# A change to a kernel

A Trainium2 kernel in Tile for eight cores. Each change is traced through the code before it is run; then its result is given, and at the end why.

## The inputs

From the reference program:

~~~python
kernel_name = 'mk_adaln_d2_jaxref_r8_e86b7f'
~~~

The reference program's inputs, by name, type and shape, before any split over the cores:

~~~text
L0_attn_x: bfloat16 [8, 1024, 128]
L0_attn_Wq: bfloat16 [512, 128]
L0_attn_Wk: bfloat16 [512, 128]
L0_attn_Wv: bfloat16 [1024, 128]
L0_ffn_w_q: bfloat16 [128, 2048]
L0_ffn_bn_gamma: bfloat16 [2048]
L0_ffn_bn_beta: bfloat16 [2048]
L0_ffn_keys: bfloat16 [8, 32, 2, 128]
L0_ffn_down_embed: bfloat16 [1024, 128]
L0_ffn_up_embed: bfloat16 [1024, 128]
L0_c: bfloat16 [8, 128]
L0_wmod: bfloat16 [128, 768]
L1_attn_W_qkva: bfloat16 [384, 128]
L1_attn_gamma: bfloat16 [128]
L1_ffn_W_r: bfloat16 [128, 128]
L1_ffn_W_k: bfloat16 [128, 128]
L1_ffn_W_v: bfloat16 [128, 128]
L1_ffn_mu_r: bfloat16 [128]
L1_ffn_mu_k: bfloat16 [128]
L1_c: bfloat16 [8, 128]
L1_wmod: bfloat16 [128, 768]
~~~

## The kernel

This version passes the check below.

~~~python
import concourse.bass as bass
import concourse.tile as tile
from concourse import mybir
from concourse.masks import make_identity
FT = mybir.ActivationFunctionType
OP = mybir.AluOpType
AX = mybir.AxisListType
ET = mybir.EngineType
f32 = mybir.dt.float32
bf16 = mybir.dt.bfloat16
f16 = mybir.dt.float16
i32 = mybir.dt.int32
PSUM = bass.MemoryType.PSUM
ALL = [list(range(8))]
LN_EXP = "natural_log_exp_and_others"
def input_shard_spec():
    core = ("core_a", "core_b", "hbm")
    return {
        "L0_attn_x": (core, None, None),
        "L0_c": (core, None),
        "L1_c": (core, None),
    }
def kernel(tc: tile.TileContext, ins: dict, outs: list) -> None:
    nc = tc.nc
    V, S, G, P = nc.vector, nc.scalar, nc.gpsimd, nc.tensor
    out = outs[0]
    with (
        tc.tile_pool(name="const", bufs=1) as cp,
        tc.tile_pool(name="work", bufs=2) as wp,
        tc.tile_pool(name="psA", bufs=2, space=PSUM) as psA,
        tc.tile_pool(name="psB", bufs=1, space=PSUM) as psB,
        tc.tile_pool(name="psC", bufs=3, space=PSUM) as psC,
    ):
        def T(shape, dt, name, tag=None):
            return cp.tile(shape, dt, name=name, tag=tag or name)
        def W(shape, dt, name, bufs=2):
            return wp.tile(shape, dt, name=name, bufs=bufs)
        def A(shape=(128, 1024), dt=f32):
            return psA.tile(list(shape), dt, name="pA")
        def B(shape=(128, 512), dt=f32):
            return psB.tile(list(shape), dt, name="pB")
        def C(shape=(128, 512), dt=f32):
            return psC.tile(list(shape), dt, name="pC")
        turn = [0]
        def BC(shape=(128, 512), dt=f32):
            turn[0] += 1
            return (B, C)[turn[0] % 2](shape, dt)
        def load(name, shape, src, eng):
            t = T(shape, bf16, name)
            eng.dma_start(out=t[:], in_=src)
            return t
        def flat(ap):
            return ap.rearrange("p a b -> p (a b)")
        def mid(ap, shape):
            return ap.unsqueeze(1).to_broadcast(shape)
        sy, sc_, gp = nc.sync, nc.scalar, nc.gpsimd
        x = load("x", [128, 8, 128], ins["L0_attn_x"][0].rearrange("(c p u) d -> p c u d", p=128, u=2), sy)
        c0 = load("c0", [128, 1], ins["L0_c"].rearrange("a k -> k a"), sc_)
        wm0 = load("wm0", [128, 768], ins["L0_wmod"][:, :], sc_)
        wq = load("wq", [128, 4, 128], ins["L0_attn_Wq"].rearrange("(g p) d -> p g d", p=128), sy)
        wk = load("wk", [128, 4, 128], ins["L0_attn_Wk"].rearrange("(g p) d -> p g d", p=128), sy)
        wv = load("wv", [128, 8, 128], ins["L0_attn_Wv"].rearrange("(g p) d -> p g d", p=128), sc_)
        S.preload_act_table_set(LN_EXP)
        ident = T([128, 128], bf16, "ident")
        make_identity(nc, ident[:])
        fq = load("fq", [128, 2048], ins["L0_ffn_w_q"][:, :], sy)
        dn = load("dn", [128, 8, 128], ins["L0_ffn_down_embed"].rearrange("(c p) d -> p c d", p=128), sy)
        keys = load("keys", [32, 8, 2, 128], ins["L0_ffn_keys"].rearrange("h k s d -> k h s d"), sy)
        gam = load("gam", [128, 16], ins["L0_ffn_bn_gamma"].rearrange("(c p) -> p c", p=128), sy)
        bet = load("bet", [128, 16], ins["L0_ffn_bn_beta"].rearrange("(c p) -> p c", p=128), sy)
        iotx = T([128, 16, 32], i32, "iotx")
        G.iota(iotx[:], pattern=[[0, 16], [1, 32]], base=0, channel_multiplier=0)
        up = T([128, 32, 128], bf16, "up")
        for k in range(4):
            gp.dma_start(out=up[k * 32:(k + 1) * 32], in_=ins["L0_ffn_up_embed"].rearrange("(i j) d -> j i d", j=32))
        c1 = load("c1", [128, 1], ins["L1_c"].rearrange("a k -> k a"), sy)
        wm1 = load("wm1", [128, 768], ins["L1_wmod"][:, :], sy)
        wa = load("wa", [128, 3, 128], ins["L1_attn_W_qkva"].rearrange("(c p) d -> p c d", p=128), sy)
        gm1 = load("gm1", [128, 1], ins["L1_attn_gamma"].rearrange("(p a) -> p a", a=1), sy)
        wst = T([128, 3, 128], bf16, "wst")
        for k, n in enumerate(("L1_ffn_W_r", "L1_ffn_W_k", "L1_ffn_W_v")):
            sy.dma_start(out=wst[:, k, :], in_=ins[n][:, :])
        mur = load("mur", [128, 1], ins["L1_ffn_mu_r"].rearrange("(p a) -> p a", a=1), sy)
        muk = load("muk", [128, 1], ins["L1_ffn_mu_k"].rearrange("(p a) -> p a", a=1), sy)
        eps = T([128, 1], f32, "eps")
        V.memset(eps[:], 1e-5)
        half20 = T([128, 1], f32, "half20")
        V.memset(half20[:], 6.931471805599453)
        one1 = T([128, 1], f32, "one1")
        V.memset(one1[:], 1.0)
        c43 = T([128, 1], f32, "c43")
        V.memset(c43[:], 43.0)
        def rsqrt(dst, v, n):
            y, a = W([128, n], f32, "rs_y"), W([128, n], f32, "rs_a")
            V.tensor_scalar(y[:].bitcast(i32), v.bitcast(i32), -0.5, float(0x5F3759DF), OP.mult, OP.add)
            for k in range(3):
                V.tensor_tensor(a[:], y[:], y[:], OP.mult)
                V.scalar_tensor_tensor(a[:], a[:], -0.5, v, OP.mult, OP.mult)
                V.scalar_tensor_tensor(dst if k == 2 else y[:], a[:], 1.5, y[:], OP.add, OP.mult)
        def ln_coef(src, t0, n):
            st, mv = W([128, n, 6], f32, "ln_st"), W([128, n, 2], f32, "ln_mv")
            rs, nb = W([128, n], f32, "ln_rs"), W([128, n], f32, "ln_nb")
            for t in range(n):
                V.bn_stats(st[:, t, :], src[:, t0 + t, :])
                V.bn_aggr(mv[:, t, :], st[:, t, :])
            S.activation(rs[:], mv[:, :, 1], FT.Ln, bias=eps[:])
            S.activation(rs[:], rs[:], FT.Exp, scale=-0.5)
            V.scalar_tensor_tensor(nb[:], mv[:, :, 0], -1.0, rs[:], OP.mult, OP.mult)
            return rs, nb
        def normalize(dst, src, t0, n, rs, nb, on_act):
            for t in range(n):
                if on_act(t):
                    S.activation(dst[:, t0 + t, :], src[:, t0 + t, :], FT.Identity, bias=nb[:, t:t + 1], scale=rs[:, t:t + 1])
                else:
                    V.tensor_scalar(dst[:, t0 + t, :], src[:, t0 + t, :], rs[:, t:t + 1], nb[:, t:t + 1], OP.mult, OP.add)
        def vcopy(d, s):
            V.tensor_copy(d, s)
        def scopy(d, s):
            S.copy(d, s)
        def mod_columns(c, wm, name, E):
            cf, sg = W([128, 1], f32, "cf"), W([128, 1], f32, "sg")
            E.tensor_copy(cf[:], c[:])
            S.activation(sg[:], cf[:], FT.Exp, scale=-1.0)
            E.tensor_scalar(sg[:], sg[:], 1.0, None, OP.add)
            V.reciprocal(sg[:], sg[:])
            rep = T([128, 128], bf16, name + "r", "mrep")
            E.tensor_tensor(sg[:], sg[:], cf[:], OP.mult)
            E.tensor_copy(rep[:], sg[:].to_broadcast([128, 128]))
            pc, mc = BC(), T([128, 6], f32, name + "c")
            for k in range(6):
                P.matmul(pc[:, k:k + 1], wm[:, k * 128:(k + 1) * 128], rep[:, 0:1], start=True, stop=True)
            (vcopy if E is V else scopy)(mc[:], pc[:, 0:6])
            E.tensor_scalar(mc[:, 1:5:3], mc[:, 1:5:3], 1.0, None, OP.add)
            clamp(E, mc[:, 2:6:3], 2)
            return rep, mc
        def clamp(E, g, n):
            lo, hi = W([128, 128], f32, "cl_lo"), W([128, 128], f32, "cl_hi")
            E.tensor_scalar(lo[:, :n], g, -0.25, None, OP.min)
            E.tensor_scalar(hi[:, :n], g, 0.25, None, OP.max)
            E.tensor_tensor(hi[:, :n], hi[:, :n], lo[:, :n], OP.subtract)
            E.tensor_scalar(g, g, 0.0, None, OP.is_ge)
            E.tensor_tensor(hi[:, :n], g, hi[:, :n], OP.mult)
            E.tensor_tensor(g, hi[:, :n], lo[:, :n], OP.add)
        def mod_rows(rep, wm, blocks, name):
            pb = BC()
            for i, k in enumerate(blocks):
                P.matmul(pb[:, i * 128:(i + 1) * 128], rep[:], wm[:, k * 128:(k + 1) * 128], start=True, stop=True)
            n = len(blocks)
            mf, mb = T([128, n, 128], f32, name + "f", "mrowf"), T([128, n, 128], bf16, name + "b")
            S.copy(flat(mf[:]), pb[:, 0:n * 128])
            for i, k in enumerate(blocks):
                if k in (1, 4):
                    G.tensor_scalar(mf[:, i, :], mf[:, i, :], 1.0, None, OP.add)
                if k in (2, 5):
                    clamp(G, mf[:, i, :], 128)
            G.tensor_copy(flat(mb[:]), flat(mf[:]))
            return mb
        def fold(mc, k, name):
            L = T([128, 128], bf16, name)
            V.tensor_scalar(L[:], ident[:], mc[:, k:k + 1], None, OP.mult)
            V.tensor_scalar(L[0:1, :], L[0:1, :], mc[0:1, k:k + 1], None, OP.subtract)
            V.tensor_copy(L[:, 0:1], mc[:, k - 1:k])
            return L
        def transpose4(pool, dst, src, t0, n, evac):
            pt = pool((128, 512), src.dtype)
            for t in range(n):
                P.transpose(pt[:, t * 128:(t + 1) * 128], src[:, t0 + t, :], ident[:])
            evac(flat(dst[:, t0:t0 + n, :]), pt[:, 0:n * 128])
        def product(dst, terms, evac):
            pa = BC()
            for o, l, m in terms:
                P.matmul(pa[:, o:o + m.shape[-1]], l, m, start=True, stop=True)
            evac(dst, pa[:])
        rep0, mc0 = mod_columns(c0, wm0, "m0", V)
        xh, h1T = T([128, 8, 128], bf16, "xh"), T([128, 8, 128], bf16, "h1T", "hs")
        wqT, wkT = T([128, 4, 128], bf16, "wqT", "rlu"), T([128, 4, 128], bf16, "wkT", "ka")
        transpose4(C, wqT, wq, 0, 4, scopy)
        transpose4(C, wkT, wk, 0, 4, scopy)
        for t0 in (0, 4):
            rs, nb = ln_coef(x, t0, 4)
            normalize(xh, x, t0, 4, rs, nb, lambda t: t % 2 == 1)
            transpose4(B, h1T, xh, t0, 4, lambda d, s: V.tensor_scalar(d, s, mc0[:, 1:2], mc0[:, 0:1], OP.mult, OP.add))
        V.memset(xh[:, :, 0:1], 1.0)
        h1f = flat(h1T[:])
        QT, KT = T([128, 4, 1024], bf16, "QT"), T([128, 4, 1024], bf16, "KT")
        def project(w, dst, g, q, evac, pool):
            pq = pool()
            P.matmul(pq[:], w[:, g, :], h1f[:, q * 512:(q + 1) * 512], start=True, stop=True)
            evac(dst[:, g, q * 512:(q + 1) * 512], pq[:])
        project(wkT, KT, 0, 0, vcopy, C)
        project(wqT, QT, 0, 0, scopy, C)
        project(wkT, KT, 0, 1, vcopy, C)
        La = fold(mc0, 1, "La")
        dga = T([128, 128], bf16, "dga")
        V.tensor_scalar(dga[:], ident[:], mc0[:, 2:3], None, OP.mult)
        tw = T([128, 8, 128], bf16, "tw", "xn")
        wvx = T([128, 8, 129], bf16, "wvx")
        V.memset(wvx[:, :, 128:129], 0.0)
        V.memset(wvx[0:1, :, 128:129], 1.0)
        def project2(w, dst, g, q):
            product(dst[:, g, q * 512:(q + 1) * 512], [(0, w[:, g, :], h1f[:, q * 512:(q + 1) * 512])], vcopy)
        def value_weights_a(h0):
            product(flat(tw[:, h0:h0 + 4, :]), [(h * 128, wv[:, h0 + h, :], dga[:]) for h in range(4)], vcopy)
        def value_weights_b(h0):
            product(wvx[:, h0:h0 + 4, 0:128], [(0, La[:], flat(tw[:, h0:h0 + 4, :]))], lambda d, p: vcopy(d, p.rearrange("p (a b) -> p a b", a=4)))
        Lt = fold(mc0, 4, "Lt")
        fx, fxT = T([128, 2048], bf16, "fx"), T([128, 16, 128], bf16, "fxT")
        dnT, dnx = T([128, 8, 128], bf16, "dnT", "o1"), T([128, 1024], bf16, "dnx")
        kT = T([128, 16, 32], bf16, "kT")
        def prep_fx(k):
            product(fx[:, k * 512:(k + 1) * 512], [(0, Lt[:], fq[:, k * 512:(k + 1) * 512])], scopy)
        def prep_fxT(k0):
            product(flat(fxT[:, k0:k0 + 4, :]), [(k * 128, fq[:, (k0 + k) * 128:(k0 + k + 1) * 128], Lt[:]) for k in range(4)], scopy)
        def prep_dnx(k):
            product(dnx[:, k * 512:(k + 1) * 512], [(0, Lt[:], flat(dnT[:])[:, k * 512:(k + 1) * 512])], scopy)
        def prep_kT(s):
            pk = BC((128, 512), bf16)
            for h in range(8):
                P.transpose(pk[:, h * 32:(h + 1) * 32], keys[:, h, s, :], ident[0:32, 0:32])
            V.tensor_copy(kT[:, s * 8:(s + 1) * 8, :], pk[:, 0:256].rearrange("p (a b) -> p a b", a=8))
        late = {}
        def prep_gb():
            late["gb"] = mod_rows(rep0, wm0, (5,), "m0")
        def prep_up(k):
            G.tensor_tensor(up[:, k * 4:(k + 1) * 4, :], up[:, k * 4:(k + 1) * 4, :], mid(late["gb"][:, 0, :], [128, 4, 128]), OP.mult)
        def prep_l1_cols():
            late["rep1"], late["mc1"] = mod_columns(c1, wm1, "m1", G)
        def prep_l1_rows():
            late["mb1"] = mod_rows(late["rep1"], wm1, (0, 1, 5), "m1")
        waT, wT = T([128, 3, 128], bf16, "waT"), T([128, 3, 128], bf16, "wT")
        wsc, wvg = T([128, 4, 128], bf16, "wsc"), T([128, 128], bf16, "wvg")
        def prep_wa():
            gs = T([128, 1], f32, "gs")
            G.tensor_scalar(gs[:], gm1[:], float(128 ** 0.5), None, OP.mult)
            transpose4(BC, waT, wa, 0, 3, lambda d, s: S.activation(d, s, FT.Copy, scale=gs[:]))
        def prep_wT():
            transpose4(BC, wT, wst, 0, 3, scopy)
            mus = T([128, 4], f32, "mus")
            G.tensor_copy(mus[:, 0:1], mur[:])
            G.tensor_copy(mus[:, 2:3], muk[:])
            G.tensor_scalar(mus[:, 1:2], mur[:], -1.0, 1.0, OP.mult, OP.add)
            G.tensor_scalar(mus[:, 3:4], muk[:], -1.0, 1.0, OP.mult, OP.add)
            for k in range(4):
                G.tensor_scalar(wsc[:, k, :], wT[:, k // 2, :], mus[:, k:k + 1], None, OP.mult)
            G.tensor_tensor(wvg[:], wT[:, 2, :], late["mb1"][:, 2, :], OP.mult)
        iot = T([128, 32, 128], f16, "iot")
        def prep_iota(k):
            G.tensor_copy(iot[:, k * 8:(k + 1) * 8, :], iotx[:, 0, k * 8:(k + 1) * 8].unsqueeze(2).to_broadcast([128, 8, 128]))
        x2 = T([128, 8, 128], f32, "x2")
        xh2, xT = T([128, 8, 128], bf16, "xh2"), T([128, 8, 128], bf16, "xT")
        def ln2(c, last):
            rs, nb = ln_coef(x2, 2 * c, 2)
            if last:
                normalize(xh2, x2, 2 * c, 2, rs, nb, lambda t: t == 1)
            else:
                for t in range(2):
                    G.tensor_scalar(xh2[:, 2 * c + t, :], x2[:, 2 * c + t, :], rs[:, t:t + 1], nb[:, t:t + 1], OP.mult, OP.add)
            (V if last else G).memset(xh2[:, 2 * c:2 * c + 2, 0:1], 1.0)
        def out_proj(ot, c, g, r):
            py = B()
            for k in range(2):
                P.matmul(py[:, k * 129:k * 129 + 129], ot[:, r, k * 128:(k + 1) * 128], wvx[:, 2 * g + r, :], start=True, stop=True)
            rl = W([128, 2], f32, "rl", 4)
            V.reciprocal(rl[:], py[:, 128:258:129])
            y, ts = W([128, 2, 128], f32, "y", 3), slice(2 * c, 2 * c + 2)
            V.tensor_tensor(y[:], py[:, 0:258].rearrange("p (a b) -> p a b", a=2)[:, :, 0:128], rl[:].unsqueeze(2).to_broadcast([128, 2, 128]), OP.mult)
            base = x if g == 0 and r == 0 else x2
            (V if c == 3 and g >= 2 else G).tensor_tensor(x2[:, ts, :], y[:], base[:, ts, :], OP.add)
        def pj(w, d, g, q):
            return lambda: project2(w, d, g, q)
        fill = {1: [pj(wkT, KT, 1, 1), lambda: value_weights_a(0)], 3: [pj(wkT, KT, 2, 0), lambda: value_weights_b(0)],
                5: [pj(wkT, KT, 2, 1), pj(wqT, QT, 3, 0)], 7: [pj(wkT, KT, 3, 0), pj(wkT, KT, 3, 1)],
                9: [lambda: value_weights_a(4), pj(wqT, QT, 0, 1)], 11: [lambda: value_weights_b(4), pj(wqT, QT, 1, 1)],
                13: [pj(wqT, QT, 2, 1), pj(wqT, QT, 3, 1)], 15: [prep_gb]}
        pool_fill = {}
        for k in range(8):
            pool_fill[16 + 4 * k] = lambda k=k: prep_up(k)
        for k in range(4):
            pool_fill[18 + 4 * k] = lambda k=k: prep_iota(k)
        units = [(c, g, j) for c in range(4) for g in range(4) for j in range(4)]
        scs = {}
        def scores(n):
            c, g, j = units[n]
            sc = A((128, 2, 2, 256))
            for k in range(2):
                for r in range(2):
                    h, o = slice(r * 64, r * 64 + 64), (2 * j + k) * 128
                    P.matmul(sc[:, r, k, :], KT[h, g, o:o + 128], QT[h, g, c * 256:(c + 1) * 256], start=True, stop=True)
            scs[n] = sc
        proj = []
        with tc.manual_schedule(engines={ET.PE}):
            project(wkT, KT, 1, 0, vcopy, C)
            project(wqT, QT, 1, 0, scopy, C)
            project(wqT, QT, 2, 0, vcopy, C)
            scores(0)
            scores(1)
            for n, (c, g, j) in enumerate(units):
                if j == 0:
                    acc = [C() for _ in range(2)]
                pe = W([128, 2, 2, 256], bf16, "gt", 3)
                ex = S.activation(pe[:].rearrange("p a b c -> p (a b c)"), scs.pop(n)[:].rearrange("p a b c -> p (a b c)"), FT.Exp)
                if n + 2 < len(units):
                    scores(n + 2)
                if j in (0, 2) and proj:
                    for f in proj.pop(0):
                        f()
                for f in fill.pop(n, ()):
                    f()
                if n in pool_fill:
                    with tc.issue_after(ex.ins):
                        pool_fill[n]()
                for k in range(2):
                    for h in range(2):
                        hs_ = slice(h * 64, h * 64 + 64)
                        P.matmul(acc[h][:].rearrange("p (a b) -> p a b", a=2), xh[hs_, 2 * j + k, :], pe[hs_, :, k, :],
                                 start=j == 0 and k == 0, stop=j == 3 and k == 1)
                if j == 3:
                    ot = W([128, 2, 256], bf16, "ot", 3)
                    o0 = W([128, 512], f32, "two")
                    V.tensor_copy(o0[:], acc[0][:])
                    V.tensor_tensor(flat(ot[:]), o0[:], acc[1][:], OP.add)
                    if n == 3:
                        proj.append([])
                    proj += [[lambda ot=ot, c=c, g=g, r=r: out_proj(ot, c, g, r)] for r in range(2)]
                    if g == 3 and c < 3:
                        proj[-1].append(lambda c=c: ln2(c, False))
                    if g == 1 and c > 1:
                        proj[-2].append(lambda c=c: transpose4(C, xT, xh2, 2 * c - 4, 2, vcopy))
            for p in proj:
                for f in p:
                    f()
            ln2(3, True)
            for k in range(4):
                prep_fx(k)
            for k in range(4):
                prep_fxT(4 * k)
            pC = C()
            for t in range(8):
                P.matmul(pC[:, 0:128], xh2[:, t, :], xh2[:, t, :], start=t == 0, stop=t == 7)
            Cs = T([128, 128], bf16, "Cs")
            V.tensor_scalar(Cs[:], pC[:, 0:128], 1.0 / 8192, None, OP.mult)
            transpose4(C, xT, xh2, 4, 4, scopy)
            mine = T([128, 32], f32, "mine")
            for k0 in (0, 8):
                pg = A()
                for k in range(8):
                    P.matmul(pg[:, k * 128:(k + 1) * 128], fx[:, (k0 + k) * 128:(k0 + k + 1) * 128], Cs[:], start=True, stop=True)
                for k in range(8):
                    j = W([128, 128], bf16, "junk")
                    V.scalar_tensor_tensor(j[:], pg[:, k * 128:(k + 1) * 128], 1.0, fxT[:, k0 + k, :], OP.mult, OP.mult,
                                           accum_out=mine[:, 16 + k0 + k:17 + k0 + k])
                V.tensor_copy(mine[:, k0:k0 + 8], pg[:].rearrange("p (a b) -> p a b", a=8)[:, :, 0])
            for t in (0, 4):
                transpose4(BC, dnT, dn, t, 4, scopy)
            for k in range(2):
                prep_kT(k)
            for k in range(2):
                prep_dnx(k)
        every = T([128, 8, 32], f32, "every")
        with tc.collective(replica_groups=ALL, shared_outs=[every[:]], sems=1) as cc:
            (recv,) = cc.sems
            inc = cc.remote_dma_broadcast_einops(every[:], mine[:], remote_sem=recv, repeat="R p f -> S p R f")
            cc.wait_inc(recv, inc, acquire=[every[:]])
        xq = xT[:].rearrange("p t (q s) -> p q t s", q=4)
        ga = T([128, 8, 32, 32], bf16, "ga")
        def gelu(i0):
            pa = A()
            for i in range(4):
                for q in range(4):
                    P.matmul(pa[q * 32:(q + 1) * 32, i * 256:(i + 1) * 256], dnx[:, (i0 + i) * 32:(i0 + i + 1) * 32], xq[:, q],
                             start=True, stop=True, tile_position=(0, q * 32))
            return S.activation(ga[:, :, i0:i0 + 4, :].rearrange("p t i s -> p i t s"), pa[:].rearrange("p (i t s) -> p i t s", i=4, t=8), FT.Gelu_apprx_tanh)
        tot = T([128, 32], f32, "tot")
        V.tensor_reduce(tot[:], every[:].rearrange("p r f -> p f r"), AX.X, OP.add)
        var = T([128, 16], f32, "var")
        V.tensor_tensor(var[:], tot[:, 0:16], tot[:, 0:16], OP.mult)
        V.tensor_tensor(var[:], tot[:, 16:32], var[:], OP.subtract)
        V.tensor_scalar(var[:], var[:], 0.0, None, OP.max)
        sc16, bi16 = T([128, 16], f32, "sc16"), T([128, 16], f32, "bi16")
        V.tensor_scalar(var[:], var[:], 1e-5, None, OP.add)
        rsqrt(sc16[:], var[:], 16)
        V.tensor_tensor(sc16[:], sc16[:], gam[:], OP.mult)
        k2 = T([128, 16, 32], bf16, "k2")
        V.tensor_tensor(k2[:], kT[:], sc16[:].unsqueeze(2).to_broadcast([128, 16, 32]), OP.mult)
        V.tensor_tensor(bi16[:], tot[:, 0:16], sc16[:], OP.mult)
        zb = T([128, 16, 128], bf16, "zb")
        G.memset(zb[:], 0.0)
        V.tensor_tensor(zb[:, :, 0], bet[:], bi16[:], OP.subtract)
        pwe = C()
        for k in range(16):
            P.matmul(pwe[:, k * 32:(k + 1) * 32], fxT[:, k, :], k2[:, k, :], start=True, stop=False)
            P.matmul(pwe[:, k * 32:(k + 1) * 32], zb[:, k, :], kT[:, k, :], start=False, stop=True)
        we = T([128, 512], bf16, "we")
        V.tensor_copy(we[:], pwe[:])
        for k in range(8):
            last = gelu(4 * k)
        sims = {}
        def sim(t):
            sims[t] = C()
            P.matmul(sims[t][:], xT[:, t, :], we[:], start=True, stop=True)
            if t >= 2:
                e = T([128, 512], f32, "sim%d" % t, {2: "x", 3: "xn", 4: "wvx", 5: "wv", 6: "dn"}.get(t))
                S.copy(e[:], sims[t][:])
                sims[t] = e
        for t in range(8):
            sim(t)
        x3 = T([128, 8, 128], f32, "x3")
        identh = T([128, 128], f16, "identh")
        V.tensor_copy(identh[:], ident[:])
        sel, RO = {}, {}
        def select(c):
            X8, Y8 = W([128, 16, 8], f32, "X8"), W([128, 16, 8], f32, "Y8")
            for u in range(2):
                psim = sims.pop(2 * c + u)
                sx = W([128, 16, 32], i32, "sx")
                V.scalar_tensor_tensor(sx[:], psim[:].bitcast(i32).rearrange("p (a b) -> p a b", a=16), -32, iotx[:], OP.bitwise_and, OP.bitwise_or)
                for h in range(8):
                    V.max(X8[:, u * 8 + h, :], sx[:, h, :].bitcast(f32))
                for h in range(8):
                    V.max(Y8[:, u * 8 + h, :], sx[:, 8 + h, :].bitcast(f32))
            xi, yi = W([128, 16, 8], i32, "xi"), W([128, 16, 8], i32, "yi")
            V.tensor_scalar(xi[:], X8[:].bitcast(i32), 31, 5, OP.bitwise_and, OP.logical_shift_left)
            V.tensor_scalar(yi[:], Y8[:].bitcast(i32), 31, None, OP.bitwise_and)
            cand, cidx = W([128, 16, 20], f32, "cand"), W([128, 16, 20], i32, "cidx")
            for E, o, a, b, op in ((V, cand, X8, Y8, OP.add), (G, cidx, xi, yi, OP.add)):
                E.tensor_tensor(o[:, :, 0:8], a[:, :, 0:1].to_broadcast([128, 16, 8]), b[:], op)
                E.tensor_tensor(o[:, :, 8:12], a[:, :, 1:2].to_broadcast([128, 16, 4]), b[:, :, 0:4], op)
                E.tensor_tensor(o[:, :, 12:16].rearrange("p h (a b) -> p h a b", a=2), a[:, :, 2:4].unsqueeze(3).to_broadcast([128, 16, 2, 2]),
                                b[:, :, 0:2].unsqueeze(2).to_broadcast([128, 16, 2, 2]), op)
                E.tensor_tensor(o[:, :, 16:20], a[:, :, 4:8], b[:, :, 0:1].to_broadcast([128, 16, 4]), op)
            V.scalar_tensor_tensor(cand[:].bitcast(i32), cand[:].bitcast(i32), -1024, cidx[:], OP.bitwise_and, OP.bitwise_or)
            best = W([128, 16, 8], f32, "best")
            for h in range(16):
                V.max(best[:, h, :], cand[:, h, :])
            d8, z = W([128, 16, 8], f32, "d8"), W([128, 16], f32, "z")
            V.tensor_tensor(d8[:], best[:], best[:, :, 0:1].to_broadcast([128, 16, 8]), OP.subtract)
            if c == 0:
                with tc.issue_after(last.ins):
                    pre = S.preload_act_table_set(LN_EXP)
                with tc.issue_after(pre.ins):
                    S.activation(d8[:], d8[:], FT.Exp)
            else:
                S.activation(d8[:], d8[:], FT.Exp)
            V.tensor_reduce(z[:], d8[:], AX.X, OP.add)
            V.reciprocal(z[:], z[:])
            pack = W([128, 3, 128], f16, "pack")
            V.tensor_tensor(pack[:, 0, :].rearrange("p (h k) -> p h k", k=8), d8[:], z[:].unsqueeze(2).to_broadcast([128, 16, 8]), OP.mult)
            ib = W([128, 2, 128], i32, "ib")
            bi = flat(best[:]).bitcast(i32)
            V.tensor_scalar(ib[:, 0, :], bi, 5, 31, OP.logical_shift_right, OP.bitwise_and)
            V.tensor_scalar(ib[:, 1, :], bi, 31, None, OP.bitwise_and)
            G.tensor_copy(pack[:, 1:3, :], ib[:])
            ppk = C((128, 512), f16)
            for k in range(3):
                P.transpose(ppk[:, k * 128:(k + 1) * 128], pack[:, k, :], identh[:])
            pkT = W([128, 3, 128], f16, "pkT")
            S.copy(flat(pkT[:]), ppk[:, 0:384])
            sel[c] = pkT
        def build(c):
            pkT = sel.pop(c)
            O = T([128, 32, 128], f16, "O%d" % c, ("QT", "KT")[c % 2])
            sh = [128, 32, 128]
            V.tensor_tensor(O[:], iot[:], mid(pkT[:, 1, :], sh), OP.is_equal)
            R2 = W([128, 32, 128], f16, "R2", 2)
            for k in range(0, 32, 8):
                R = W([128, 8, 128], f16, "R")
                V.tensor_tensor(R[:], iot[:, k:k + 8, :], mid(pkT[:, 2, :], [128, 8, 128]), OP.is_equal)
                V.tensor_tensor(R2[:, k:k + 8, :], R[:], mid(pkT[:, 0, :], [128, 8, 128]), OP.mult)
            RO[c] = (R2, O)
        def tokens(c):
            R, O = RO.pop(c)
            pgs = [A((128, 32, 32)) for _ in range(2)]
            for s_ in range(32):
                for q in range(4):
                    for u in range(2):
                        tk = q * 32 + s_
                        P.matmul(pgs[u][q * 32:(q + 1) * 32, s_, :], R[u * 64:(u + 1) * 64, :, tk], O[u * 64:(u + 1) * 64, :, tk],
                                 start=True, stop=True, tile_position=(u * 64, q * 32))
            return pgs
        def mix(c, pgs):
            py = B()
            for u in range(2):
                t = 2 * c + u
                gt, m = W([128, 32, 32], bf16, "gt", 3), W([128, 32, 32], bf16, "m")
                S.copy(gt[:], pgs[u][:].rearrange("p s i -> p i s"))
                V.tensor_tensor(m[:], gt[:], ga[:, t], OP.mult)
                for i in range(32):
                    for q in range(4):
                        P.matmul(py[q * 32:(q + 1) * 32, u * 128:(u + 1) * 128], m[q * 32:(q + 1) * 32, i, :], up[q * 32:(q + 1) * 32, i, :],
                                 start=i == 0, stop=i == 31, tile_position=(q * 32, q * 32))
            V.tensor_tensor(flat(x3[:, 2 * c:2 * c + 2, :]), py[:, 0:256], flat(x2[:, 2 * c:2 * c + 2, :]), OP.add)
        x4 = T([128, 8, 128], f32, "x4", "fq")
        xh4, xnT = T([128, 8, 128], bf16, "xh4", "xh2b"), T([128, 4, 128, 2], bf16, "xnT")
        ys, o1 = T([128, 4, 256], f32, "ys", "fx"), T([128, 4, 128, 2], bf16, "o1")
        hs = T([128, 1025], bf16, "hs")
        V.memset(hs[:, 0:1], 0.0)
        ob = T([128, 8, 128], bf16, "ob", "xh")
        def sigmoid(dst, src, n):
            e = W([128, n], f32, "sg_e")
            S.activation(e[:], src, FT.Relu, bias=c43[:])
            S.activation(e[:], e[:], FT.Exp, scale=-1.0, bias=c43[:])
            S.activation(e[:], e[:], FT.Ln, bias=one1[:])
            S.activation(dst, e[:], FT.Exp, scale=-1.0)
        def layer1(c):
            t0 = 2 * c
            rs, nb = ln_coef(x3, t0, 2)
            xh3, h3 = W([128, 2, 128], f16, "xh3"), W([128, 2, 128], f16, "h3")
            for t in range(2):
                S.activation(xh3[:, t, :], x3[:, t0 + t, :], FT.Identity, bias=nb[:, t:t + 1], scale=rs[:, t:t + 1])
            V.tensor_tensor(h3[:], xh3[:], mid(mb1[:, 1, :], [128, 2, 128]), OP.mult)
            V.tensor_tensor(h3[:], h3[:], mid(mb1[:, 0, :], [128, 2, 128]), OP.add)
            nn, sq = W([128, 2], f32, "nn"), W([128, 2, 128], f16, "sq")
            for t in range(2):
                S.activation(sq[:, t, :], h3[:, t, :], FT.Square, accum_out=nn[:, t:t + 1])
            V.tensor_scalar(nn[:], nn[:], 1e-24, None, OP.max)
            S.activation(nn[:], nn[:], FT.Ln, scale=2.0 ** 20)
            S.activation(nn[:], nn[:], FT.Exp, scale=-0.5, bias=half20[:])
            xn = W([128, 2, 128], bf16, "xnb")
            for t in range(2):
                V.tensor_scalar(xn[:, t, :], h3[:, t, :], nn[:, t:t + 1], None, OP.mult)
            pt = C((128, 512), bf16)
            for t in range(2):
                P.transpose(pt[:, t * 128:(t + 1) * 128], xn[:, t, :], ident[:])
            S.copy(xnT[:, c].rearrange("p a u -> p u a"), pt[:, 0:256].rearrange("p (u a) -> p u a", u=2))
            xc = flat(xnT[:, c])
            pa, pq = C(), C()
            P.matmul(pa[:, 0:256], waT[:, 2, :], xc, start=True, stop=True)
            P.matmul(pa[:, 256:512], waT[:, 1, :], xc, start=True, stop=True)
            P.matmul(pq[:, 0:256], waT[:, 0, :], xc, start=True, stop=True)
            sa = W([128, 256], f32, "sa")
            sigmoid(sa[:], pa[:, 0:256], 256)
            V.tensor_tensor_scan(ys[:, c, :], sa[:], pa[:, 256:512], 0.0 if c == 0 else ys[:, c - 1, 255:256], OP.mult, OP.add)
            V.scalar_tensor_tensor(flat(o1[:, c]), pq[:, 0:256], mc1[:, 2:3], ys[:, c, :], OP.mult, OP.mult)
            pt = C((128, 512), bf16)
            for t in range(2):
                P.transpose(pt[:, t * 128:(t + 1) * 128], o1[:, c, :, t], ident[:])
            V.tensor_tensor(flat(x4[:, t0:t0 + 2, :]), pt[:, 0:256], flat(x3[:, t0:t0 + 2, :]), OP.add)
            rs, nb = ln_coef(x4, t0, 2)
            for t in range(2):
                S.activation(xh4[:, t0 + t, :], x4[:, t0 + t, :], FT.Identity, bias=nb[:, t:t + 1], scale=rs[:, t:t + 1])
            pt = C((128, 512), bf16)
            for t in range(2):
                P.transpose(pt[:, t * 128:(t + 1) * 128], xh4[:, t0 + t, :], ident[:])
            o = 1 + c * 256
            S.activation(hs[:, o:o + 256].rearrange("p (a u) -> p u a", u=2), pt[:, 0:256].rearrange("p (u a) -> p u a", u=2), FT.Identity,
                         bias=mc1[:, 3:4], scale=mc1[:, 4:5])
            now, prev = hs[:, o:o + 256], hs[:, o - 1:o + 255]
            pk, prv = C(), C()
            P.matmul(pk[:, 0:256], wsc[:, 2, :], now, start=True, stop=False)
            P.matmul(pk[:, 0:256], wsc[:, 3, :], prev, start=False, stop=True)
            rl, ka = W([128, 256], bf16, "relu"), W([128, 128, 2], bf16, "ka2")
            S.activation(rl[:], pk[:, 0:256], FT.Relu)
            V.tensor_tensor(flat(ka[:]), rl[:], rl[:], OP.mult)
            for t in range(2):
                P.matmul(prv[:, t * 128:(t + 1) * 128], now.rearrange("p (a u) -> p a u", u=2)[:, :, t], wsc[:, 0, :], start=True, stop=False)
                P.matmul(prv[:, t * 128:(t + 1) * 128], prev.rearrange("p (a u) -> p a u", u=2)[:, :, t], wsc[:, 1, :], start=False, stop=True)
                P.matmul(prv[:, 256 + t * 128:384 + t * 128], ka[:, :, t], wvg[:], start=True, stop=True)
            sr = W([128, 256], f32, "sr")
            sigmoid(sr[:], prv[:, 0:256], 256)
            V.tensor_tensor(sr[:], prv[:, 256:512], sr[:], OP.mult)
            oc = flat(ob[:, t0:t0 + 2, :])
            V.tensor_tensor(oc, sr[:], flat(x4[:, t0:t0 + 2, :]), OP.add)
            allo = T([128, 8, 256], bf16, "allo%d" % c, ("fxT", "zb", "keys", "allo3")[c])
            with tc.collective(replica_groups=ALL, shared_outs=[allo[:]], sems=1) as cc:
                (rcv,) = cc.sems
                inc = cc.remote_dma_broadcast_einops(allo[:], oc, remote_sem=rcv, repeat="R p f -> S p R f")
                cc.wait_inc(rcv, inc, acquire=[allo[:]])
            dst = out.rearrange("r (c p u) d -> c p r (u d)", p=128, u=2)[c]
            sy.dma_start(out=dst[:, 0:4], in_=allo[:, 0:4, :])
            sc_.dma_start(out=dst[:, 4:8], in_=allo[:, 4:8, :])
        pg = {}
        select(0)
        build(0)
        pg[0] = tokens(0)
        prep_l1_cols()
        prep_l1_rows()
        prep_wa()
        prep_wT()
        mc1, mb1 = late["mc1"], late["mb1"]
        select(1)
        build(1)
        mix(0, pg.pop(0))
        pg[1] = tokens(1)
        select(2)
        build(2)
        mix(1, pg.pop(1))
        pg[2] = tokens(2)
        select(3)
        build(3)
        layer1(0)
        mix(2, pg.pop(2))
        layer1(1)
        pg[3] = tokens(3)
        mix(3, pg.pop(3))
        layer1(2)
        layer1(3)
~~~

## The check

Each version is built for the chip and then run in the instruction-level simulator with its race detector on. The run must end, and the outputs must be finite and agree with the reference within bounds. A version can fail by a data race, a semaphore race, a deadlock, NaN or inf, wrong values, a read of memory that it has not written, or a refusal by the build. The simulator fills memory that was never written with NaN and refuses most reads of bytes that still belong to an earlier tile. Tile gives a tile its slot at its first write; tiles of one tag take their slots in the order in which the code first writes them, while other ready work may be reordered; a deadlock over slots is found when the kernel is built.

## Change 1, to the kernel above

~~~diff
--- before.py
+++ after.py
@@ -84,6 +84,8 @@
         muk = load("muk", [128, 1], ins["L1_ffn_mu_k"].rearrange("(p a) -> p a", a=1), sy)
         eps = T([128, 1], f32, "eps")
         V.memset(eps[:], 1e-5)
+        mhalf = T([128, 2], f32, "mhalf")
+        V.memset(mhalf[:], -0.5)
         half20 = T([128, 1], f32, "half20")
         V.memset(half20[:], 6.931471805599453)
         one1 = T([128, 1], f32, "one1")
@@ -97,16 +99,27 @@
                 V.tensor_tensor(a[:], y[:], y[:], OP.mult)
                 V.scalar_tensor_tensor(a[:], a[:], -0.5, v, OP.mult, OP.mult)
                 V.scalar_tensor_tensor(dst if k == 2 else y[:], a[:], 1.5, y[:], OP.add, OP.mult)
-        def ln_coef(src, t0, n):
+        def ln_coef(src, t0, n, on_act=True):
             st, mv = W([128, n, 6], f32, "ln_st"), W([128, n, 2], f32, "ln_mv")
             rs, nb = W([128, n], f32, "ln_rs"), W([128, n], f32, "ln_nb")
             for t in range(n):
                 V.bn_stats(st[:, t, :], src[:, t0 + t, :])
                 V.bn_aggr(mv[:, t, :], st[:, t, :])
+            if not on_act:
+                G.tensor_scalar(rs[:], mv[:, :, 1], 1e-5, None, OP.add)
+                G.tensor_tensor(rs[:], rs[:], mhalf[:, 0:n], OP.pow)
+                G.tensor_tensor(nb[:], mv[:, :, 0], rs[:], OP.mult)
+                G.tensor_scalar(nb[:], nb[:], -1.0, None, OP.mult)
+                return rs, nb
             S.activation(rs[:], mv[:, :, 1], FT.Ln, bias=eps[:])
             S.activation(rs[:], rs[:], FT.Exp, scale=-0.5)
             V.scalar_tensor_tensor(nb[:], mv[:, :, 0], -1.0, rs[:], OP.mult, OP.mult)
             return rs, nb
+        def scale_shift(d, s, rs, nb, on_v):
+            if on_v:
+                V.tensor_scalar(d, s, rs, nb, OP.mult, OP.add)
+            else:
+                S.activation(d, s, FT.Identity, bias=nb, scale=rs)
         def normalize(dst, src, t0, n, rs, nb, on_act):
             for t in range(n):
                 if on_act(t):
@@ -249,7 +262,7 @@
         x2 = T([128, 8, 128], f32, "x2")
         xh2, xT = T([128, 8, 128], bf16, "xh2"), T([128, 8, 128], bf16, "xT")
         def ln2(c, last):
-            rs, nb = ln_coef(x2, 2 * c, 2)
+            rs, nb = ln_coef(x2, 2 * c, 2, last)
             if last:
                 normalize(xh2, x2, 2 * c, 2, rs, nb, lambda t: t == 1)
             else:
@@ -257,15 +270,19 @@
                     G.tensor_scalar(xh2[:, 2 * c + t, :], x2[:, 2 * c + t, :], rs[:, t:t + 1], nb[:, t:t + 1], OP.mult, OP.add)
             (V if last else G).memset(xh2[:, 2 * c:2 * c + 2, 0:1], 1.0)
         def out_proj(ot, c, g, r):
-            py = B()
+            py = (C if c == 3 and g == 3 and r == 0 else B)()
             for k in range(2):
                 P.matmul(py[:, k * 129:k * 129 + 129], ot[:, r, k * 128:(k + 1) * 128], wvx[:, 2 * g + r, :], start=True, stop=True)
             rl = W([128, 2], f32, "rl", 4)
             V.reciprocal(rl[:], py[:, 128:258:129])
+            if c == 3 and g >= 2:
+                for k in range(2):
+                    V.scalar_tensor_tensor(x2[:, 2 * c + k, :], py[:, k * 129:k * 129 + 128], rl[:, k:k + 1], x2[:, 2 * c + k, :], OP.mult, OP.add)
+                return
             y, ts = W([128, 2, 128], f32, "y", 3), slice(2 * c, 2 * c + 2)
             V.tensor_tensor(y[:], py[:, 0:258].rearrange("p (a b) -> p a b", a=2)[:, :, 0:128], rl[:].unsqueeze(2).to_broadcast([128, 2, 128]), OP.mult)
             base = x if g == 0 and r == 0 else x2
-            (V if c == 3 and g >= 2 else G).tensor_tensor(x2[:, ts, :], y[:], base[:, ts, :], OP.add)
+            G.tensor_tensor(x2[:, ts, :], y[:], base[:, ts, :], OP.add)
         def pj(w, d, g, q):
             return lambda: project2(w, d, g, q)
         fill = {1: [pj(wkT, KT, 1, 1), lambda: value_weights_a(0)], 3: [pj(wkT, KT, 2, 0), lambda: value_weights_b(0)],
@@ -389,11 +406,14 @@
         pwe = C()
         for k in range(16):
             P.matmul(pwe[:, k * 32:(k + 1) * 32], fxT[:, k, :], k2[:, k, :], start=True, stop=False)
-            P.matmul(pwe[:, k * 32:(k + 1) * 32], zb[:, k, :], kT[:, k, :], start=False, stop=True)
+            pw = P.matmul(pwe[:, k * 32:(k + 1) * 32], zb[:, k, :], kT[:, k, :], start=False, stop=True)
         we = T([128, 512], bf16, "we")
         V.tensor_copy(we[:], pwe[:])
-        for k in range(8):
-            last = gelu(4 * k)
+        for k in range(3):
+            gelu(4 * k)
+        with tc.issue_after(pw.ins):
+            for k in range(3, 8):
+                last = gelu(4 * k)
         sims = {}
         def sim(t):
             sims[t] = C()
@@ -495,23 +515,31 @@
         hs = T([128, 1025], bf16, "hs")
         V.memset(hs[:, 0:1], 0.0)
         ob = T([128, 8, 128], bf16, "ob", "xh")
-        def sigmoid(dst, src, n):
+        def sigmoid(dst, src, n, fast):
             e = W([128, n], f32, "sg_e")
+            if fast:
+                S.activation(e[:], src, FT.Exp, scale=-1.0)
+                V.tensor_scalar(e[:], e[:], 1e30, 1.0, OP.min, OP.add)
+                V.reciprocal(dst, e[:])
+                return
             S.activation(e[:], src, FT.Relu, bias=c43[:])
             S.activation(e[:], e[:], FT.Exp, scale=-1.0, bias=c43[:])
             S.activation(e[:], e[:], FT.Ln, bias=one1[:])
             S.activation(dst, e[:], FT.Exp, scale=-1.0)
         def layer1(c):
-            t0 = 2 * c
+            t0, fast = 2 * c, c == 3
             rs, nb = ln_coef(x3, t0, 2)
             xh3, h3 = W([128, 2, 128], f16, "xh3"), W([128, 2, 128], f16, "h3")
             for t in range(2):
-                S.activation(xh3[:, t, :], x3[:, t0 + t, :], FT.Identity, bias=nb[:, t:t + 1], scale=rs[:, t:t + 1])
+                scale_shift(xh3[:, t, :], x3[:, t0 + t, :], rs[:, t:t + 1], nb[:, t:t + 1], fast and t == 0)
             V.tensor_tensor(h3[:], xh3[:], mid(mb1[:, 1, :], [128, 2, 128]), OP.mult)
             V.tensor_tensor(h3[:], h3[:], mid(mb1[:, 0, :], [128, 2, 128]), OP.add)
             nn, sq = W([128, 2], f32, "nn"), W([128, 2, 128], f16, "sq")
             for t in range(2):
-                S.activation(sq[:, t, :], h3[:, t, :], FT.Square, accum_out=nn[:, t:t + 1])
+                if fast:
+                    V.scalar_tensor_tensor(sq[:, t, :], h3[:, t, :], 1.0, h3[:, t, :], OP.mult, OP.mult, accum_out=nn[:, t:t + 1])
+                else:
+                    S.activation(sq[:, t, :], h3[:, t, :], FT.Square, accum_out=nn[:, t:t + 1])
             V.tensor_scalar(nn[:], nn[:], 1e-24, None, OP.max)
             S.activation(nn[:], nn[:], FT.Ln, scale=2.0 ** 20)
             S.activation(nn[:], nn[:], FT.Exp, scale=-0.5, bias=half20[:])
@@ -528,7 +556,7 @@
             P.matmul(pa[:, 256:512], waT[:, 1, :], xc, start=True, stop=True)
             P.matmul(pq[:, 0:256], waT[:, 0, :], xc, start=True, stop=True)
             sa = W([128, 256], f32, "sa")
-            sigmoid(sa[:], pa[:, 0:256], 256)
+            sigmoid(sa[:], pa[:, 0:256], 256, fast)
             V.tensor_tensor_scan(ys[:, c, :], sa[:], pa[:, 256:512], 0.0 if c == 0 else ys[:, c - 1, 255:256], OP.mult, OP.add)
             V.scalar_tensor_tensor(flat(o1[:, c]), pq[:, 0:256], mc1[:, 2:3], ys[:, c, :], OP.mult, OP.mult)
             pt = C((128, 512), bf16)
@@ -537,7 +565,7 @@
             V.tensor_tensor(flat(x4[:, t0:t0 + 2, :]), pt[:, 0:256], flat(x3[:, t0:t0 + 2, :]), OP.add)
             rs, nb = ln_coef(x4, t0, 2)
             for t in range(2):
-                S.activation(xh4[:, t0 + t, :], x4[:, t0 + t, :], FT.Identity, bias=nb[:, t:t + 1], scale=rs[:, t:t + 1])
+                scale_shift(xh4[:, t0 + t, :], x4[:, t0 + t, :], rs[:, t:t + 1], nb[:, t:t + 1], fast and t == 0)
             pt = C((128, 512), bf16)
             for t in range(2):
                 P.transpose(pt[:, t * 128:(t + 1) * 128], xh4[:, t0 + t, :], ident[:])
@@ -552,12 +580,14 @@
             S.activation(rl[:], pk[:, 0:256], FT.Relu)
             V.tensor_tensor(flat(ka[:]), rl[:], rl[:], OP.mult)
             for t in range(2):
-                P.matmul(prv[:, t * 128:(t + 1) * 128], now.rearrange("p (a u) -> p a u", u=2)[:, :, t], wsc[:, 0, :], start=True, stop=False)
-                P.matmul(prv[:, t * 128:(t + 1) * 128], prev.rearrange("p (a u) -> p a u", u=2)[:, :, t], wsc[:, 1, :], start=False, stop=True)
-                P.matmul(prv[:, 256 + t * 128:384 + t * 128], ka[:, :, t], wvg[:], start=True, stop=True)
+                r = pk[:, 256 + t * 128:384 + t * 128]
+                P.matmul(r, now.rearrange("p (a u) -> p a u", u=2)[:, :, t], wsc[:, 0, :], start=True, stop=False)
+                P.matmul(r, prev.rearrange("p (a u) -> p a u", u=2)[:, :, t], wsc[:, 1, :], start=False, stop=True)
+            for t in range(2):
+                P.matmul(prv[:, t * 128:(t + 1) * 128], ka[:, :, t], wvg[:], start=True, stop=True)
             sr = W([128, 256], f32, "sr")
-            sigmoid(sr[:], prv[:, 0:256], 256)
-            V.tensor_tensor(sr[:], prv[:, 256:512], sr[:], OP.mult)
+            sigmoid(sr[:], pk[:, 256:512], 256, fast)
+            V.tensor_tensor(sr[:], prv[:, 0:256], sr[:], OP.mult)
             oc = flat(ob[:, t0:t0 + 2, :])
             V.tensor_tensor(oc, sr[:], flat(x4[:, t0:t0 + 2, :]), OP.add)
             allo = T([128, 8, 256], bf16, "allo%d" % c, ("fxT", "zb", "keys", "allo3")[c])
@@ -579,18 +609,11 @@
         mc1, mb1 = late["mc1"], late["mb1"]
         select(1)
         build(1)
-        mix(0, pg.pop(0))
-        pg[1] = tokens(1)
-        select(2)
-        build(2)
-        mix(1, pg.pop(1))
-        pg[2] = tokens(2)
-        select(3)
-        build(3)
-        layer1(0)
-        mix(2, pg.pop(2))
-        layer1(1)
-        pg[3] = tokens(3)
-        mix(3, pg.pop(3))
-        layer1(2)
-        layer1(3)
+        for c in range(4):
+            mix(c, pg.pop(c))
+            if c < 3:
+                pg[c + 1] = tokens(c + 1)
+            layer1(c)
+            if c < 2:
+                select(c + 2)
+                build(c + 2)
~~~

### Trace

1. The diff, hunk by hunk.
 - `mhalf` is a new [128,2] f32 tile, memset by VectorE.
 - `ln_coef` gains a GpSimd branch with `OP.pow`, and `scale_shift` is added.
 - `ln2` passes `last`, so c=0..2 take the GpSimd branch.
 - `out_proj` takes a C tile for (3,3,0), and for c=3, g>=2 it writes `x2` directly.
 - `pw` names the last matmul into `pwe`; gelu 3..7 are traced under `issue_after(pw.ins)`.
 - `sigmoid` gains `fast`, and `layer1(3)` uses it along with VectorE squares.
 - The r-gate products move from `prv` to `pk[:, 256:512]`, and the value products move to `prv[:, 0:256]`.
 - The tail becomes a loop over c.

2. `mhalf`: `V.memset(mhalf[:], -0.5)` writes both columns. The only reader is `mhalf[:, 0:n]`, and `on_act=False` comes only from `ln2`, where n=2. The shapes [128,2], [128,2] and [128,2] agree. The tile costs 8 bytes before padding. A rough sum of the const tiles is near 130 KiB and of the work tiles near 76 KiB, together still under about 208 KiB.

3. GpSimd branch: does any operand lie in PSUM? `mv`, `rs`, `nb` and `mhalf` come from `wp` and `cp`, all SBUF. `mv[:, :, 1]` has step 2, two elements. Values: rs = (var+1e-5)^-0.5 and nb = -mean*rs, the same as Exp(-0.5*Ln(var+eps)) and its product. The base is at least 1e-5, so the power is finite. Whether `pow` is legal as a two-tensor GpSimd op, the Trainium skill does not say; no printed line refuses it. Each Pool instruction reads the same partitions that it wrote, so the cross-core stale read does not arise, and Tile adds the waits.

4. `out_proj`, first trips: c=0 takes B, then `y`, then the GpSimd add, with base `x` for g=0, r=0. These trips are unchanged. For c=3, g=2, r=0, `py` is B; columns 0..127 and 129..256 hold values, and 128 and 257 hold the sums. `py[:, k*129:k*129+128]` gives 0:128 and 129:257, correct. `rl[:, k:k+1]` is a per-partition scalar. One input is PSUM, the other is `x2` in SBUF, so the limit of one PSUM tensor input holds. In-place `x2` is an exact overlap. The earlier GpSimd add into `x2` (g=1) is a tracked dependency.

5. The C tile: does it hang the manually ordered PE queue? After n=59 `proj` holds three entries. n=60 and n=62 pop two, and n=63 adds two, leaving (3,2,1), (3,3,0), (3,3,1). The psC pool has three slots, and both `acc` tiles of unit 63 are released by `V.tensor_copy(o0[:], acc[0][:])` and the add into `ot`. The (3,3,0) matmul needs that `ot` anyway. VectorE waits for no later PE instruction there, so a slot frees. `pC` for the covariance comes later and finds slots freed in the same way.

6. `issue_after(pw.ins)`: does a cycle form? gelu 3..7 put their PE matmuls behind the final `pwe` matmul. That matmul needs `fxT`, `k2`, `zb`, `kT` and a C slot; `k2` needs the `every` collective. None needs a gelu result, and the A tiles that fill `mine` for that collective are traced before gelu 0. A-tag order remains gelu 0..7, then `tokens(0)`. `last` is bound on trip k=7, and `select(0)` reads it later. So the edges all point backward.

7. `sigmoid` fast: Exp(-x), then min 1e30 and +1, then the reciprocal. At x=0 this gives 1/2. Could Exp overflow? That needs x below about -88. The inputs are products of normalized rows with weights: `xn` has unit norm, scaled by gamma*sqrt(128) in `waT`, and `hs` is a layer norm with modulation. A magnitude of 88 is implausible, and the min would cap the final value even so. The first element of `tensor_tensor_scan` gets an f32 `sa` as before.

8. VectorE squares and `scale_shift`: the accumulator form matches the one filling `mine`, with `accum_out` an f32 column and one column per t. `nn` therefore has both columns written before the max. `tensor_scalar` takes two f32 [P,1] scalars, of one dtype as the vector page requires. The argument order (rs, nb) is mult then add, as in the Identity form.

9. `pk` bank: the first group writes 0:256 with start then stop; then r for t=0 at 256:384, then t=1 at 384:512. Does a start clear a live group? The Trainium skill's PSUM page says that a first matmul clears the written-bits over the whole 2 KiB bank on its quadrants, not the data. Each group ends before the next starts, in code order; an interleave would break sums. Tile's bank-level tracking orders same-bank TensorE writes by queue order, and TensorE matmuls complete in program order. So data in 0:256 survives.

10. Collision on `pk`: ScalarE `S.activation(rl[:], pk[:, 0:256], FT.Relu)` is traced before the r matmuls. Different columns of one bank still collide physically. Tile's bank tracker serializes two engines within a tensor, so the r matmuls wait for the Relu. `prv` then gets only the value products, read by the multiply as `prv[:, 0:256]`. `sr` is from `pk[:, 256:512]`, by t in the same order. Live C tiles are `pk` and `prv`; the preceding `pt` is released by the `hs` activation, which fits three slots.

11. Tail loop.
 - c=0: mix(0), tokens(1) from build(1), layer1(0), select(2), build(2).
 - c=1: mix(1), tokens(2), layer1(1), select(3), build(3).
 - c=2: mix(2), tokens(3), layer1(2).
 - c=3: mix(3), layer1(3).

 Every `RO[c]` exists before its pop. `O2` reuses QT after tokens(0), and `O3` reuses KT after tokens(1). `R2` has two slots, and the third, in build(2), follows tokens(0). tokens(c+1) needs both A slots, released by the two `gt` copies of mix(c), traced just before.

12. Sequence state: layer1 runs 0,1,2,3, so `ys[:, c - 1, 255:256]` and `hs[:, o - 1]` are written first. x3 for pair c comes from mix(c), immediately before. `allo` tags fxT, zb and keys had their last readers before the tail; collective order is the same on all cores. `mc1` and `mb1` are bound before the loop.

13. Weighing: no read lacks a writer, and no slot cycle appears. The riskiest new access is PE writing `pk[:, 256:512]` while ScalarE reads `pk[:, 0:256]`; the Relu line traced ahead, under bank-level tracking, closes it. The remaining doubt is the legality of `pow` on GpSimd. The forecast is that the version passes.

Verdict before the run: it passes the check (chance of passing: 85 in 100).

### Result

The version produced NaN or inf.

~~~text
concourse.bass_interp.WorkerFailure: Worker process crashed during simulation: 1 (exit code 1), 3 (exit code 1), 4 (exit code 1), 5 (exit code 1), 6 (exit code 1), 7 (exit code 1), 8 (exit code 1)
Worker 1 raised bass_rust.NonfiniteError: dt.float32@pC_4825_set+256:[[512, 128], [1, 256]]_acted has 16 nonfinite elements, 0.048828125%
(The other workers' errors are in this exception's `raised`, and on stderr.)
~~~

## Trying a fix

Worker 1 reports 16 nonfinite elements of the 128 x 256 in a `pC` tile at column offset 256, under a name ending in `_acted`. Likely that is the activation of `pk[:, 256:512]`, the r gate that `sigmoid(sr[:], pk[:, 256:512], 256, fast)` reads. For c == 3 the change applies `FT.Exp` with `scale=-1.0` straight to it. An entry below about -88.7 gives more than f32 holds, so inf arises before `OP.min` with 1e30 can act; step 7 raised this and dismissed it. The slow path's Relu with `c43` limits the exponent to 43 first. A NaN in one token's `hs` would spoil a whole 128-wide row, not 16 entries. The repair can bound the argument before Exp; doing so inside `sigmoid` also covers the `sa` gate.

~~~diff
--- before.py
+++ after.py
@@ -519,6 +519,7 @@
             e = W([128, n], f32, "sg_e")
             if fast:
-                S.activation(e[:], src, FT.Exp, scale=-1.0)
-                V.tensor_scalar(e[:], e[:], 1e30, 1.0, OP.min, OP.add)
+                V.tensor_scalar(e[:], src, -43.0, None, OP.max)
+                S.activation(e[:], e[:], FT.Exp, scale=-1.0)
+                V.tensor_scalar(e[:], e[:], 1.0, None, OP.add)
                 V.reciprocal(dst, e[:])
                 return
~~~

With x held at -43 or above, Exp(-x) is at most about 4.7e18, so the sum and its reciprocal stay finite, and the gate has the slow path's floor. VectorE now reads one PSUM input into the existing `e`; no tile or slot is added, and Tile orders the accesses to `pk` and `pa`. A fault hidden in the last output pair or in the order of the tail remains possible, but few instructions follow this gate. Chance of passing: 90 in 100.

The patched version passed the check.

The run confirms that bounding the input before Exp is enough for the check; the patched version was not run on a chip. It removes the overflow itself, since the argument of Exp is now at most 43. It gives up only the two-instruction form before the reciprocal: VectorE has one more instruction. `S.activation(sg[:], cf[:], FT.Exp, scale=-1.0)` in `mod_columns` is still unbounded and passes with these inputs.

## Why change 1 failed

The check lists NaN or inf as a failure, and this run shows that it is counted on an activation's result, not only on the outputs. Before the change, the Relu with `c43` protected every call of `sigmoid`.

On a chip the min would, by the code's arithmetic, turn inf into 1e30 and the reciprocal into about 1e-30, a proper sigmoid value (not run), so only the checker objects.

The trace in hindsight. Step 7 went wrong. It asked the right question, "Could Exp overflow?", and then closed it with "A magnitude of 88 is implausible, and the min would cap the final value even so." The first half was never computed: `hs` is scaled by `mc1[:, 4:5]`, multiplied by `wsc` and summed over 128 channels in each of two products, and no printed value bounds that sum. The second half is true of the result only: one instruction writes `e`, and the next one caps it.

The printed code gave the warning. The path that c=3 left began with `FT.Relu, bias=c43[:]`, a clamp that c=0 to 2 still carry.

Step 13 then ranked the `pk` bank access and `pow` as the risks. The patched version keeps both as the change wrote them, and it passes.

To carry over. When a sigmoid built from Exp loses a clamp that stood before the Exp, bound the Exp input itself: a min placed after it repairs the value but does not satisfy a check that rejects inf in an activation's result.
